# A change to a kernel

A Trainium2 kernel in raw Bass. Each change is traced through the code before it is run; then its result is given, and at the end why.

## The inputs

From the reference program:

~~~python
kernel_name = 'mk_adj_ffn_d4_adj_256_5ec9c3'
~~~

The reference program's inputs, by name, type and shape:

~~~text
x: float32 [1024, 256]
adj: int32 [1024, 1024]
L0_gnn_neigh: float32 [1024, 256]
L0_gnn_edge_emb: float32 [100000, 32]
L0_gnn_Wx1: float32 [256, 32]
L0_gnn_bx1: float32 [32]
L0_gnn_Wx2: float32 [32, 32]
L0_gnn_bx2: float32 [32]
L0_gnn_Wn1: float32 [256, 32]
L0_gnn_bn1: float32 [32]
L0_gnn_Wn2: float32 [32, 32]
L0_gnn_bn2: float32 [32]
L0_gnn_We: float32 [32, 32]
L0_gnn_be: float32 [32]
L0_gnn_Wv: float32 [256, 128]
L0_gnn_bv: float32 [128]
L0_gnn_Wfe: float32 [32, 128]
L0_gnn_bfe: float32 [128]
L0_gnn_Wfx: float32 [256, 128]
L0_gnn_bfx: float32 [128]
L0_ffn_gate_w: float32 [256, 16]
L0_ffn_gate_b: float32 [16]
L0_ffn_w1: float32 [16, 256, 512]
L0_ffn_b1: float32 [16, 512]
L0_ffn_w2: float32 [16, 512, 256]
L0_ffn_b2: float32 [16, 256]
L0_ffn_gamma: float32 [256]
L0_ffn_beta: float32 [256]
L1_gnn_W: float32 [256, 256]
L1_gnn_a_src: float32 [4, 64]
L1_gnn_a_dst: float32 [4, 64]
L1_ffn_gate_w: float32 [256, 8]
L1_ffn_gate_b: float32 [8]
L1_ffn_W1: float32 [8, 256, 512]
L1_ffn_b1: float32 [8, 512]
L1_ffn_W2: float32 [8, 512, 256]
L1_ffn_b2: float32 [8, 256]
L2_gnn_w1: float32 [256, 256]
L2_gnn_w2: float32 [256, 256]
L2_gnn_w3: float32 [256, 256]
L2_gnn_bias: float32 [256]
L2_ffn_Wr: float32 [256, 8]
L2_ffn_W1s: float32 [256, 1024]
L2_ffn_b1s: float32 [1024]
L2_ffn_W2s: float32 [1024, 256]
L2_ffn_b2s: float32 [256]
L2_ffn_W1p: float32 [8, 256, 1024]
L2_ffn_b1p: float32 [8, 1024]
L2_ffn_W2p: float32 [8, 1024, 256]
L2_ffn_b2p: float32 [8, 256]
L3_gnn_W: float32 [256, 256]
L3_gnn_a: float32 [512, 1]
L3_gnn_wtrans: float32 [512, 256]
L3_ffn_gate_w: float32 [256, 16]
L3_ffn_gate_b: float32 [16]
L3_ffn_w1: float32 [16, 256, 512]
L3_ffn_w2: float32 [16, 256, 512]
L3_ffn_w3: float32 [16, 512, 256]
~~~

## The kernel

This version passes the check below. Parts that the changes do not touch are left out, as marked.

~~~python
import concourse.bass as bass
from concourse import mybir
from contextlib import ExitStack
P = 128
N = 1024
NT = N // P
D = 256
DC = D // P
EPS = 1e-5
MASKED = -1e30
UN = 4
def build(nc, A, out, stop=99):
    F32, BF16, I32, U32 = mybir.dt.float32, mybir.dt.bfloat16, mybir.dt.int32, mybir.dt.uint32
    F32R = mybir.dt.float32r
    ALU, ACT, AX = mybir.AluOpType, mybir.ActivationFunctionType, mybir.AxisListType
# ... lines 16 to 20 left out
    xn_rows = nc.dram_tensor("xn_rows", [N, D], F32, kind="Internal").ap()
# ... lines 22 to 24 left out
    with top:
# ... lines 26 to 28 left out
        xn = keep("xn", [P, NT, D + 1])
        xnT = keep("xnT", [P, DC, N])
        neg = keep("neg", [P, NT, N])
        ident = keep("ident", [P, P])
        ones_b = keep("ones_b", [P, P], BF16)
        before_b = keep("before_b", [P, P], BF16)
        iota_128 = keep("iota_128", [P, NT])
        iota_un = keep("iota_un", [P, NT])
        before_e = keep("before_e", [P, 16, 16])
# ... lines 38 to 41 left out
        wts = keep("wts", [P, 2, NT])
        etab = keep("etab", [1, 32], I32)
        more = keep("more", [1, 1], I32)
        table = keep("table", [P, 32], U32)
        dest = keep("dest", [P, 32], U32)
        own = keep("own", [P, 32])
        iota_row = keep("iota_row", [P, P])
        iota_p = keep("iota_p", [P, 1])
        pair_row = keep("pair_row", [P, 2, NT])
# ... lines 51 to 56 left out
            def sb(self, name, shape, dt=F32):
                return self.ctx.enter_context(nc.sbuf_tensor(f"{self.name}_{name}", shape, dt))
            def ps(self, name, shape, dt=F32):
                return self.ctx.enter_context(nc.psum_tensor(f"{self.name}_{name}", shape, dt))
            def sem(self, name):
                sems.append(nc.alloc_semaphore(f"{self.name}_{name}"))
                return sems[-1]
            def block(self):
                return self.ctx.enter_context(nc.Block(no_gpsimd_drain=True))
            def __exit__(self, *a):
                return self.ctx.__exit__(*a)
        def linker(eng, sem):
            count = [0]
            def link(ins):
                count[0] += 1
                ins.then_inc(sem, 1)
                eng.wait_ge(sem, count[0])
            return link
        def bc(ap, shape):
            return ap.to_broadcast(shape)
        def norm_gpsimd(pool, var_ready, rstd_ready):
            pool.wait_ge(var_ready, 1)
            nc.gpsimd.tensor_scalar(mean_var[:, :, 1:2], mean_var[:, :, 1:2], EPS, None, ALU.add)\
                .then_inc(rstd_ready, 1)
            pool.wait_ge(rstd_ready, 1)
            nc.gpsimd.tensor_tensor(rstd[:, :, :], mean_var[:, :, 1:2], power[:, :, :], ALU.pow)\
                .then_inc(rstd_ready, 1)
# ... lines 84 to 102 left out
        def norm_scalar(act, tps, tp_ready, xnT_ready):
            for t in range(NT):
                act.wait_ge(tp_ready, t + 1)
                nc.scalar.activation(xnT[:, :, t * P:(t + 1) * P], tps[t % len(tps)][:, :, :], ACT.Copy)\
                    .then_inc(xnT_ready, 1)
# ... lines 108 to 110 left out
            loaded, made, made_v = ph.sem("loaded"), ph.sem("made"), ph.sem("made_v")
            block = ph.block()
            @block.sync
            def _(sp):
                sp.dma_start(x[:, :, :], A["x"].rearrange("(t p) d -> p t d", p=P)).then_inc(loaded, 16)
                sp.dma_start(neighT[:, :, :], A["neighT"].rearrange("(c p) n -> p c n", p=P))\
                    .then_inc(neigh_loaded, 16)
                sp.wait_ge(loaded, 16)
# ... lines 119 to 159 left out
            exped, weighed, finished = ph.sem("exped"), ph.sem("weighed"), ph.sem("finished")
# ... lines 161 to 238 left out
                def turn(u):
                    pe.wait_ge(shifted, u + 1)
                    for hf in range(2):
                        if u >= 2:
                            pe.wait_ge(exped, 2 * (u - 2) + hf + 1)
                        for c in range(hf * NT // 2, (hf + 1) * NT // 2):
                            ins = nc.tensor.transpose(tp[u % 2][:, c, :], lm[u % 2][:, c * P:(c + 1) * P],
                                                      ident[:, :])
                        ins.then_inc(turned, 1)
# ... lines 248 to 268 left out
        def graph0():
            HID, OUT, ED = 32, 128, 32
            with Phase("g0") as ph:
# ... lines 272 to 277 left out
                with Phase("p0") as pp:
# ... lines 279 to 297 left out
                    loaded = pp.sem("loaded")
                    var_ready, rstd_ready = pp.sem("var_ready"), pp.sem("rstd_ready")
                    xn_ready, tp_ready, xnT_ready = pp.sem("xn"), pp.sem("tp"), pp.sem("xnT")
                    vd, mm, copied, tanhed = pp.sem("vd"), pp.sem("mm"), pp.sem("copied"), pp.sem("tanhed")
# ... lines 302 to 311 left out
                    ALL = 16 * len(loads)
                    @blk.sync
                    def _(sp):
                        for dst, src in loads:
                            sp.dma_start(dst, src).then_inc(loaded, 16)
                        for t in range(NT):
                            sp.dma_start(adj[:, t, :], A["adj"][t * P:(t + 1) * P, :]).then_inc(adj_loaded[t], 16)
                        sp.wait_ge(loaded, ALL)
                        sp.wait_ge(neigh_loaded, 16)
# ... lines 321 to 362 left out
                    def _(pool):
                        norm_gpsimd(pool, var_ready, rstd_ready)
# ... lines 365 to 407 left out
                S = ph.ps("S", [P, 2, 512])
# ... lines 409 to 432 left out
        def graph1():
            H, DH, SLOPE = 4, 64, 0.2
            with Phase("g1") as ph:
# ... lines 436 to 439 left out
                with Phase("p1") as pp:
# ... lines 441 to 445 left out
                    tps = [pp.ps(f"tps{n}", [P, DC, P]) for n in range(2)]
                    ps = [pp.ps(f"ps{n}", [P, 512]) for n in range(4)]
                    loaded, zeroed = pp.sem("loaded"), pp.sem("zeroed")
                    var_ready, rstd_ready = pp.sem("var_ready"), pp.sem("rstd_ready")
                    xn_ready, tp_ready, xnT_ready = pp.sem("xn"), pp.sem("tp"), pp.sem("xnT")
                    vd, mm, copied, spread = pp.sem("vd"), pp.sem("mm"), pp.sem("copied"), pp.sem("spread")
                    blk = pp.block()
                    ALL = 16 * (1 + 2 * H)
                    @blk.sync
                    def _(sp):
                        sp.dma_start(w[:, :, :], A["L1_gnn_WT"].rearrange("(c p) n -> p c n", p=P)).then_inc(loaded, 16)
                        sp.wait_ge(zeroed, 1)
                        for h in range(H):
                            part = slice(h % 2 * DH, (h % 2 + 1) * DH)
                            sp.dma_start(a_src[part, h // 2, h:h + 1], A["L1_gnn_a_src"][h, :].unsqueeze(1))\
                                .then_inc(loaded, 16)
                            sp.dma_start(a_dst[part, h, :], A["L1_gnn_a_dst"][h, :].unsqueeze(1)).then_inc(loaded, 16)
                        sp.wait_ge(loaded, ALL)
# ... lines 464 to 498 left out
                    def _(pool):
                        norm_gpsimd(pool, var_ready, rstd_ready)
                    @blk.scalar
                    def _(act):
                        norm_scalar(act, tps, tp_ready, xnT_ready)
# ... lines 504 to 545 left out
        def graph2():
            KINDS = 3
            with Phase("g2") as ph:
# ... lines 549 to 555 left out
                tps = [ph.ps(f"tps{n}", [P, DC, P]) for n in range(2)]
                psh = [ph.ps(f"psh{n}", [P, KINDS + 1, D]) for n in range(2)]
                pso = [ph.ps(f"pso{n}", [P, D]) for n in range(2)]
                loaded, vd, mm, split = ph.sem("loaded"), ph.sem("vd"), ph.sem("mm"), ph.sem("split")
                adjT_loaded = [ph.sem(f"adjT_loaded{n}") for n in range(2)]
                masked, summed, added = ph.sem("masked"), ph.sem("summed"), ph.sem("added")
                var_ready, rstd_ready = ph.sem("var_ready"), ph.sem("rstd_ready")
                xn_ready, tp_ready, xnT_ready = ph.sem("xn"), ph.sem("tp"), ph.sem("xnT")
# ... lines 564 to 605 left out
                def _(pool):
                    norm_gpsimd(pool, var_ready, rstd_ready)
                @block.scalar
                def _(act):
                    norm_scalar(act, tps, tp_ready, xnT_ready)
                    for t in range(NT):
                        act.wait_ge(cut, t + 1)
                        nc.scalar.activation(high[:, t, :, :], first12[t % 2][:, :, :], ACT.Copy).then_inc(rounded, 1)
# ... lines 614 to 646 left out
        def graph3():
            SLOPE = 0.2
            with Phase("g3") as ph:
# ... lines 650 to 653 left out
                with Phase("p3") as pp:
# ... lines 655 to 658 left out
                    tps = [pp.ps(f"tps{n}", [P, DC, P]) for n in range(2)]
                    ps = [pp.ps(f"ps{n}", [P, 512]) for n in range(4)]
                    loaded = pp.sem("loaded")
                    var_ready, rstd_ready = pp.sem("var_ready"), pp.sem("rstd_ready")
                    xn_ready, tp_ready, xnT_ready = pp.sem("xn"), pp.sem("tp"), pp.sem("xnT")
                    vd, mm, copied, spread = pp.sem("vd"), pp.sem("mm"), pp.sem("copied"), pp.sem("spread")
                    blk = pp.block()
                    @blk.sync
                    def _(sp):
                        sp.dma_start(w[:, :, :], A["L3_gnn_W"].rearrange("(c p) n -> p c n", p=P)).then_inc(loaded, 16)
                        sp.dma_start(a[:, :, :, :].rearrange("p k c o -> p (k c o)"),
                                     A["L3_gnn_aT"]).then_inc(loaded, 16)
                        sp.wait_ge(loaded, 32)
# ... lines 672 to 698 left out
                    def _(pool):
                        norm_gpsimd(pool, var_ready, rstd_ready)
                    @blk.scalar
                    def _(act):
                        norm_scalar(act, tps, tp_ready, xnT_ready)
                    @blk.vector
                    def _(dve):
# ... lines 706 to 708 left out
                        nc.vector.tensor_copy(a2b[:, :, :], bc(a[:, 1, :, :], [P, DC, P])).then_inc(spread, 1)
# ... lines 710 to 738 left out
                tp = [ph.ps(f"tp{n}", [P, K4, P]) for n in range(2)]
                pz = [ph.ps(f"pz{n}", [P, D]) for n in range(2)]
                loaded, turned, hpT_ready, mm = ph.sem("loaded"), ph.sem("turned"), ph.sem("hpT_ready"), ph.sem("mm")
                low_ready, ex_ready, done, vd = ph.sem("low_ready"), ph.sem("ex_ready"), ph.sem("done"), ph.sem("vd")
                block = ph.block()
                @block.sync
                def _(sp):
                    sp.dma_start(wt[:, :, :], A["L3_gnn_wtrans"].rearrange("(k p) n -> p k n", p=P)).then_inc(loaded, 16)
                    sp.wait_ge(loaded, 16)
                @block.tensor
                def _(pe):
                    def turn(t):
                        if t >= 2:
                            pe.wait_ge(hpT_ready, t - 1)
                        for k in range(K4):
                            ins = nc.tensor.transpose(tp[t % 2][:, k, :], hp[:, t, k // DC, k % DC * P:(k % DC + 1) * P],
                                                      ident[:, :])
                        ins.then_inc(turned, 1)
                    turn(0)
                    pe.wait_ge(loaded, 16)
# ... lines 759 to 769 left out
                def _(act):
                    for t in range(NT + 1):
                        if t < NT:
# ... lines 773 to 775 left out
                            nc.scalar.activation(hpT[:, t % 2, :, :], tp[t % 2][:, :, :], ACT.Copy).then_inc(hpT_ready, 1)
# ... lines 777 to 781 left out
                def _(dve):
                    link = linker(dve, vd)
                    for t in range(NT):
                        dve.wait_ge(mm, t + 1)
                        nc.vector.tensor_scalar(low[:, t % 2, :], pz[t % 2][:, :], 0.0, None, ALU.min).then_inc(low_ready, 1)
                        dve.wait_ge(ex_ready, t + 1)
                        link(nc.vector.scalar_tensor_tensor(out=z[:, t % 2, :], in0=pz[t % 2][:, :], scalar=0.0,
# ... lines 789 to 975 stand in the diff
                  for t in range(NT)]
            y_loaded = [ph.sem(f"y_loaded{t}") for t in range(NT)]
            var_ready, rstd_ready = ph.sem("var_ready"), ph.sem("rstd_ready")
            loaded, vd, stored, ready = ph.sem("loaded"), ph.sem("vd"), ph.sem("stored"), ph.sem("ready")
            if post_norm:
                z = ph.sb("z", [P, NT, D])
                gamma, beta = ph.sb("gamma", [P, D]), ph.sb("beta", [P, D])
            def load(sp):
# ... lines 984 to 986 left out
                if post_norm:
                    for dst, name in ((gamma, "L0_ffn_gamma"), (beta, "L0_ffn_beta")):
                        sp.dma_start(dst[:, :], A[name].unsqueeze(0).to_broadcast([P, D])).then_inc(loaded, 16)
                    sp.wait_ge(loaded, 32)
                if final:
                    o_v = out.rearrange("(t p) d -> p t d", p=P)
                    for t in range(NT):
                        sp.wait_ge(ready, t + 1)
                        sp.dma_start(o_v[:, t, :], x[:, t, :]).then_inc(stored, 16)
                    sp.wait_ge(stored, 16 * NT)
# ... lines 997 to 999 left out
            def add(dve):
                link = linker(dve, vd)
                for t in range(NT):
# ... lines 1003 to 1009 left out
                    nc.vector.scalar_tensor_tensor(out=acc, in0=yg[t][:, 1, :], scalar=wts[:, 1, t:t + 1],
                                                   in1=acc, op0=ALU.mult, op1=ALU.add).then_inc(ready, 1)
                if post_norm:
# ... lines 1013 to 1018 left out
                    ins.then_inc(var_ready, 1)
                    dve.wait_ge(var_ready, 1)
                    dve.wait_ge(loaded, 32)
# ... lines 1022 to 1026 left out
                    dve.wait_ge(rstd_ready, 2)
                    for t in range(NT):
                        ins = nc.vector.scalar_tensor_tensor(
                            out=z[:, t, :], in0=z[:, t, :], scalar=rstd[:, t, :], in1=beta[:, :],
                            op0=ALU.mult, op1=ALU.add)
# ... lines 1032 to 1038 stand in the diff
            FC = F // P
# ... lines 1040 to 1046 stand in the diff
                xs = [ph.sb(f"xs{n}", [P, D]) for n in range(UN)]
                ys = [ph.sb(f"ys{n}", [P, D]) for n in range(UN)]
                idx = [ph.sb(f"idx{n}", [P, 1], U32) for n in range(UN)]
                to = [ph.sb(f"to{n}", [P, 1], U32) for n in range(UN)]
                xsT = [ph.sb(f"xsT{n}", [P, DC, P]) for n in range(2)]
                hT = [xnT[:, n, 0:F].rearrange("p (f q) -> p f q", q=P) for n in range(2)]
                h_hi, h_lo = ([ph.sb(f"{k}{n}", [P, FC, P], F32R) for n in range(2)] for k in ("h_hi", "h_lo"))
                w2_hi, w2_lo = ([ph.sb(f"{k}{n}", [P, FC * D], F32R) for n in range(2)] for k in ("w2_hi", "w2_lo"))
# ... lines 1055 to 1063 stand in the diff
                y_stored = [ph.sem(f"y_stored{n}") for n in range(UN)]
                idx_ready, to_ready = ph.sem("idx_ready"), ph.sem("to_ready")
# ... lines 1066 to 1068 left out
                combine_load, combine_rstds, combine_add = combine(ph, shared, post_norm, final, w1)
                block = ph.block()
# ... lines 1071 to 1076 stand in the diff
                            step(i, b)
                    with eng.Fori(2, T // UN) as i:
                        with eng.If(i < further + 2):
# ... lines 1080 to 1084 left out
                def early(i, b, n):
                    return isinstance(i, int) and UN * i + b < n
                @block.sync
                def _(sp):
                    def step(i, b):
# ... lines 1090 to 1098 left out
                        sp.dma_start(w2[b][:, :], w2_v[bass.ds(e, 1), :, :].rearrange("a p c -> (a p) c"), **other)\
                            .then_inc(w2_loaded[b], 16)
# ... lines 1101 to 1106 stand in the diff
                @block.gpsimd
                def _(pool):
                    def store(i, b, signal):
                        t = UN * i + b
                        pool.wait_ge(y_ready, t + 1)
                        nc.gpsimd.tensor_copy(to[b][:, :], dest[:, bass.ds(t, 1)]).then_inc(to_ready, 1)
# ... lines 1113 to 1117 left out
                    def load(i, b):
                        t = UN * i + b
                        if not early(i, b, UN):
                            pool.wait_ge(turned, t - UN + 1)
                            pool.wait_ge(xs_loaded[b], 16 * i)
                        if isinstance(i, int) and t < first:
                            pool.dma_start(xs[b][:, :], xn_rows[t * P:(t + 1) * P, :]).then_inc(xs_loaded[b], 16)
                            return
                        nc.gpsimd.tensor_copy(idx[b][:, :], table[:, bass.ds(t - first, 1)]).then_inc(idx_ready, 1)
                        pool.wait_ge(idx_ready, t - first + 1)
                        pool.nop(nofuse=True)
                        pool.indirect_dma_start(out=xs[b][:, :], out_offset=None, in_=xn_rows[:, :],
                                                in_offset=bass.IndirectOffsetOnAxis(ap=idx[b][:, :], axis=0))\
                            .then_inc(xs_loaded[b], 16)
                    def step(i, b):
# ... lines 1133 to 1138 stand in the diff
                        store(last, b, last_stored)
                    combine_rstds(pool)
                @block.tensor
                def _(pe):
                    def turn(i, b):
                        t = UN * i + b
                        pe.wait_ge(xs_loaded[b], 16 * (i + 1))
                        if not early(i, b, 2):
                            pe.wait_ge(xsT_ready, t - 1)
                        for c in range(DC):
                            ins = nc.tensor.transpose(pT[b % 2][:, c, :], xs[b][:, c * P:(c + 1) * P], ident[:, :])
                        ins.then_inc(turned, 1)
# ... lines 1151 to 1174 left out
                    def step(i, b):
                        turn(i, b)
                        if not early(i, b, 1):
# ... lines 1178 to 1183 stand in the diff
                    fall(last, UN - 1)
                @block.scalar
                def _(act):
                    def step(i, b):
# ... lines 1188 to 1198 left out
                        else:
                            if not early(i, b, 2):
                                act.wait_ge(h_split, t - 1)
                            for f in range(FC):
                                b1 = w1[b][:, DC * F + f:DC * F + f + 1]
                                ins = nc.scalar.activation(hT[b % 2][:, f, :], pH[b % 2][:, f, :],
                                                           ACT.Relu if kind == "relu" else ACT.Gelu, bias=b1)
# ... lines 1206 to 1211 stand in the diff
                    def copy(i, b):
                        t = UN * i + b
                        dve.wait_ge(turned, t + 1)
                        if not early(i, b, 2):
                            dve.wait_ge(h_summed, t - 1)
                        nc.vector.tensor_copy(xsT[b % 2][:, :, :], pT[b % 2][:, :, :]).then_inc(xsT_ready, 1)
                    def product(i, b):
# ... lines 1219 to 1222 left out
                        nc.vector.tensor_tensor(hT[b % 2], sg[b % 2][:, :, :], pH[b % 2][:, FC:2 * FC, :],
                                                ALU.mult).then_inc(h_ready, 1)
                    def split_w2(i, b):
                        dve.wait_ge(w2_rounded, UN * i + b + 1)
                        nc.vector.tensor_tensor(w2_lo[b % 2][:, :], w2[b][:, :], w2_hi[b % 2][:, :].bitcast(F32),
                                                ALU.subtract).then_inc(w2_split, 1)
                    def split_h(i, b):
                        dve.wait_ge(h_rounded, UN * i + b + 1)
                        nc.vector.tensor_tensor(h_lo[b % 2][:, :, :], hT[b % 2], h_hi[b % 2][:, :, :].bitcast(F32),
                                                ALU.subtract).then_inc(h_split, 1)
# ... lines 1233 to 1242 left out
                    def step(i, b):
                        copy(i, b)
                        if not early(i, b, 1):
                            split_w2(*before(i, b, 1))
                            if kind == "silu":
                                product(*before(i, b, 1))
# ... lines 1249 to 1254 stand in the diff
                        product(last, UN - 1)
                    split_h(last, UN - 1)
# ... lines 1257 to 1259 left out
        def early_out():
            with Phase("early") as ph:
                stored = ph.sem("stored")
                block = ph.block()
                @block.sync
                def _(sp):
# ... lines 1266 to 1273 stand in the diff
                  graph1,
                  lambda: ffn(1, 8, 512, "gelu", "L1_ffn_gate_w", "L1_ffn_gate_b", all_probs=True),
                  graph2,
                  lambda: ffn(2, 8, 1024, "gelu", "L2_ffn_Wr", None, shared=1),
# ... lines 1278 to 1316 left out
def kernel(**inputs):
# ... lines 1318 to 1322 left out
    A = {n: nc.dram_tensor(n + "_in", v.shape, mybir.dt.from_np(v.dtype), kind="ExternalInput").ap()
# ... lines 1324 to 1328 left out
~~~

## The check

Each version is built for the chip and then run in the instruction-level simulator with its race detector on. The run must end, and the outputs must be finite and agree with the reference within bounds. A version can fail by a data race, a semaphore race, a deadlock, NaN or inf, wrong values, a read of memory that it has not written, or a refusal by the build. The simulator fills memory that was never written with NaN and refuses most reads of bytes that still belong to an earlier tile.

## Change 1, to the kernel above

~~~diff
--- before.py
+++ after.py
@@ -789,187 +789,179 @@
                                                             in1=ex[:, t % 2, :], op0=ALU.max, op1=ALU.add))
                         nc.vector.scalar_tensor_tensor(out=x[:, t, :], in0=z[:, t % 2, :], scalar=-1.0, in1=x[:, t, :],
                                                        op0=ALU.add, op1=ALU.add).then_inc(done, 1)
-        def gate(L, E, gw_name, gb_name, all_probs, shared):
+        def gate(ph, L, E, gw_name, gb_name, all_probs, shared, tps, room):
             first = NT if shared else 0
             T = loop_tiles(E, first)
             R = T - first
-            with Phase(f"r{L}") as ph:
-                gw = ph.sb("gw", [P, DC, E])
-                gb = ph.sb("gb", [P, E])
-                lg = ph.sb("lg", [P, NT, E])
-                ez = ph.sb("ez", [P, NT, E])
-                v8 = ph.sb("v8", [P, NT, 8])
-                i8 = ph.sb("i8", [P, NT, 8], U32)
-                idx = ph.sb("idx", [P, NT, 2])
-                oh = ph.sb("oh", [P, 2, NT, E])
-                both = ph.sb("both", [P, NT, E], BF16)
-                cnt = ph.sb("cnt", [P, E, 1])
-                over = ph.sb("over", [P, E, NT])
-                tiles = ph.sb("tiles", [P, E])
-                prev = ph.sb("prev", [P, E, E])
-                base = ph.sb("base", [P, E])
-                upto = ph.sb("upto", [P, E])
-                rank = ph.sb("rank", [P, NT, E])
-                prod = ph.sb("prod", [P, 2, NT, E])
-                posf = ph.sb("posf", [P, 2, NT])
-                pos = ph.sb("pos", [P, 2, NT], U32)
-                row_f, none = ph.sb("row_f", [P, R]), ph.sb("none", [P, R])
-                row_i = ph.sb("row_i", [P, R], U32)
-                slot_i, tile_i = ph.sb("slot_i", [P, 2 * NT], U32), ph.sb("tile_i", [P, 2 * NT], U32)
-                slot_f, tile_f = ph.sb("slot_f", [P, 2 * NT, 1]), ph.sb("tile_f", [P, 2 * NT, 1])
-                on_slot = ph.sb("on_slot", [P, 2 * NT, P], BF16)
-                on_tile = ph.sb("on_tile", [P, 2 * NT, R])
-                token = ph.sb("token", [P, 2 * NT, 2, R], BF16)
-                tokens = ph.sb("tokens", [P, 2, R])
-                past = ph.sb("past", [1, R, E])
-                et = ph.sb("et", [1, R])
-                used = ph.sb("used", [1, NT])
-                usedf = ph.sb("usedf", [1, 1])
-                den = ph.sb("den", [P, 3, NT])
-                tps = [ph.ps(f"tps{n}", [P, DC, P]) for n in range(4)]
-                psl = ph.ps("psl", [P, NT, E])
-                psr = ph.ps("psr", [P, NT, E])
-                psc = ph.ps("psc", [P, E])
-                pst = ph.ps("pst", [P, 2, R])
-                loaded, vd, mm, exped = ph.sem("loaded"), ph.sem("vd"), ph.sem("mm"), ph.sem("exped")
-                onehot, placed, centred = ph.sem("onehot"), ph.sem("placed"), ph.sem("centred")
-                stored = ph.sem("stored")
-                var_ready, rstd_ready = ph.sem("var_ready"), ph.sem("rstd_ready")
-                xn_ready, tp_ready, xnT_ready = ph.sem("xn"), ph.sem("tp"), ph.sem("xnT")
-                block = ph.block()
-                ALL = 32 if gb_name else 16
-                @block.sync
-                def _(sp):
-                    sp.dma_start(gw[:, :, :], A[gw_name].rearrange("(c p) n -> p c n", p=P)).then_inc(loaded, 16)
-                    if gb_name:
-                        sp.dma_start(gb[:, :], A[gb_name].unsqueeze(0).to_broadcast([P, E])).then_inc(loaded, 16)
-                    sp.wait_ge(xn_ready, NT)
-                    sp.dma_start(xn_rows.rearrange("(t p) d -> p t d", p=P), xn[:, :, 0:D]).then_inc(stored, 16)
-                    sp.wait_ge(stored, 16)
-                @block.tensor
-                def _(pe):
-                    def turn(t):
-                        pe.wait_ge(xn_ready, t + 1)
-                        if t >= 4:
-                            pe.wait_ge(xnT_ready, t - 3)
-                        for c in range(DC):
-                            ins = nc.tensor.transpose(tps[t % 4][:, c, :], xn[:, t, c * P:(c + 1) * P], ident[:, :])
-                        ins.then_inc(tp_ready, 1)
-                    for t in range(3):
-                        turn(t)
-                    pe.wait_ge(loaded, ALL)
-                    for t in range(NT):
-                        if t + 3 < NT:
-                            turn(t + 3)
-                        pe.wait_ge(xnT_ready, t + 1)
-                        for c in range(DC):
-                            ins = nc.tensor.matmul(psl[:, t, :], xnT[:, c, t * P:(t + 1) * P], gw[:, c, :],
-                                                   start=(c == 0), stop=(c == DC - 1))
-                    ins.then_inc(mm, 1)
-                    pe.wait_ge(onehot, 1)
-                    for t in range(NT):
-                        for q in range(t + 1):
-                            nc.tensor.matmul(psr[:, t, :], (before_b if q == t else ones_b)[:, :], both[:, q, :],
-                                             start=(q == 0), stop=(q == t))
-                    for q in range(NT):
-                        ins = nc.tensor.matmul(psc[:, :], ones_b[:, :], both[:, q, :], start=(q == 0), stop=(q == NT - 1))
-                    ins.then_inc(mm, 1)
-                    pe.wait_ge(placed, 1)
-                    for q in range(2 * NT):
-                        ins = nc.tensor.matmul(pst[:, :, :], on_slot[:, q, :], token[:, q, :, :],
-                                               start=(q == 0), stop=(q == 2 * NT - 1))
-                    ins.then_inc(mm, 1)
-                @block.scalar
-                def _(act):
-                    norm_scalar(act, tps, tp_ready, xnT_ready)
-                    act.wait_ge(centred, 1)
-                    nc.scalar.activation(ez[:, :, :], ez[:, :, :], ACT.Exp)
-                    nc.scalar.activation(den[:, 0, :], den[:, 0, :], ACT.Exp).then_inc(exped, 1)
-                @block.gpsimd
-                def _(pool):
-                    norm_gpsimd(pool, var_ready, rstd_ready)
-                @block.vector
-                def _(dve):
-                    link = linker(dve, vd)
-                    norm_vector(dve, link, var_ready, rstd_ready, xn_ready)
-                    dve.wait_ge(mm, 1)
-                    dve.wait_ge(loaded, ALL)
-                    if gb_name:
-                        link(nc.vector.tensor_tensor(lg[:, :, :], psl[:, :, :], bc(gb[:, :].unsqueeze(1), [P, NT, E]),
-                                                     ALU.add))
-                    else:
-                        link(nc.vector.tensor_copy(lg[:, :, :], psl[:, :, :]))
-                    for t in range(NT):
-                        ins = nc.vector.max(out=v8[:, t, :], in_=lg[:, t, :])
-                    link(ins)
-                    for t in range(NT):
-                        ins = nc.vector.max_index(out=i8[:, t, :], in_max=v8[:, t, :], in_values=lg[:, t, :])
-                    link(ins)
-                    link(nc.vector.tensor_copy(idx[:, :, :], i8[:, :, 0:2]))
-                    for k in range(2):
-                        ins = nc.vector.tensor_tensor(oh[:, k, :, :], bc(iota_row[:, 0:E].unsqueeze(1), [P, NT, E]),
-                                                      bc(idx[:, :, k:k + 1], [P, NT, E]), ALU.is_equal)
-                    link(ins)
-                    nc.vector.tensor_tensor(both[:, :, :], oh[:, 0, :, :], oh[:, 1, :, :], ALU.add).then_inc(onehot, 1)
-                    nc.vector.tensor_tensor(ez[:, :, :], lg[:, :, :], bc(v8[:, :, 0:1], [P, NT, E]), ALU.subtract)
-                    nc.vector.tensor_tensor(den[:, 0, :], v8[:, :, 1], v8[:, :, 0], ALU.subtract).then_inc(centred, 1)
-                    dve.wait_ge(exped, 1)
-                    if all_probs:
-                        link(nc.vector.tensor_reduce(den[:, 1, :], ez[:, :, :], AX.X, ALU.add))
-                    else:
-                        link(nc.vector.tensor_scalar(den[:, 1, :], den[:, 0, :], 1.0, None, ALU.add))
-                    link(nc.vector.reciprocal(wts[:, 0, :], den[:, 1, :]))
-                    nc.vector.tensor_tensor(wts[:, 1, :], den[:, 0, :], wts[:, 0, :], ALU.mult)
-                    dve.wait_ge(mm, 2)
-                    link(nc.vector.tensor_copy(cnt[:, :, 0], psc[:, :]))
-                    link(nc.vector.tensor_tensor(over[:, :, :], bc(cnt[:, :, :], [P, E, NT]),
-                                                 bc(iota_128[:, :].unsqueeze(1), [P, E, NT]), ALU.is_gt))
-                    link(nc.vector.tensor_reduce(tiles[:, :], over[:, :, :], AX.X, ALU.add))
-                    link(nc.vector.tensor_tensor(prev[:, :, :], bc(tiles[:, :].unsqueeze(1), [P, E, E]),
-                                                 before_e[:, 0:E, 0:E], ALU.mult))
-                    link(nc.vector.tensor_reduce(base[:, :], prev[:, :, :], AX.X, ALU.add))
-                    nc.vector.tensor_tensor(upto[:, :], base[:, :], tiles[:, :], ALU.add)
-                    link(nc.vector.scalar_tensor_tensor(out=rank[:, :, :], in0=bc(base[:, :].unsqueeze(1), [P, NT, E]),
-                                                        scalar=float(P), in1=psr[:, :, :], op0=ALU.mult, op1=ALU.add))
-                    for k in range(2):
-                        ins = nc.vector.tensor_tensor(prod[:, k, :, :], oh[:, k, :, :], rank[:, :, :], ALU.mult)
-                    link(ins)
-                    link(nc.vector.tensor_reduce(posf[:, :, :], prod[:, :, :, :], AX.X, ALU.add))
-                    link(nc.vector.tensor_copy(pos[:, :, :], posf[:, :, :]))
-                    pairs = pos[:, :, :].rearrange("p k t -> p (k t)")
-                    nc.vector.tensor_scalar(slot_i[:, :], pairs, P - 1, None, ALU.bitwise_and)
-                    link(nc.vector.tensor_scalar(tile_i[:, :], pairs, P.bit_length() - 1, None, ALU.logical_shift_right))
-                    nc.vector.tensor_copy(slot_f[:, :, 0], slot_i[:, :])
-                    link(nc.vector.tensor_copy(tile_f[:, :, 0], tile_i[:, :]))
-                    link(nc.vector.tensor_tensor(on_tile[:, :, :], bc(iota_row[:, 0:R].unsqueeze(1), [P, 2 * NT, R]),
-                                                 bc(tile_f[:, :, :], [P, 2 * NT, R]), ALU.is_equal))
-                    nc.vector.tensor_tensor(token[:, :, 0, :], on_tile[:, :, :],
-                                            bc(pair_row[:, :, :].rearrange("p k t -> p (k t)").unsqueeze(2), [P, 2 * NT, R]),
-                                            ALU.mult)
-                    nc.vector.tensor_scalar(token[:, :, 1, :], on_tile[:, :, :], iota_p[:, :], None, ALU.mult)
-                    nc.vector.tensor_tensor(on_slot[:, :, :], bc(iota_row[:, :].unsqueeze(1), [P, 2 * NT, P]),
-                                            bc(slot_f[:, :, :], [P, 2 * NT, P]), ALU.is_equal).then_inc(placed, 1)
-                    link(nc.vector.tensor_tensor(past[:, :, :], bc(upto[0:1, :].unsqueeze(1), [1, R, E]),
-                                                 bc(iota_row[0:1, 0:R].unsqueeze(2), [1, R, E]), ALU.is_le))
-                    link(nc.vector.tensor_reduce(et[:, :], past[:, :, :], AX.X, ALU.add))
-                    if shared:
-                        nc.vector.memset(etab[0:1, 0:first], E)
-                        nc.vector.tensor_copy(dest[:, 0:first], own[:, 0:first])
-                    nc.vector.tensor_scalar(etab[0:1, first:T], et[:, :], float(E - 1), None, ALU.min)
-                    link(nc.vector.tensor_scalar(used[:, :], iota_un[0:1, :], float(first), upto[0:1, E - 1:E],
-                                                 ALU.subtract, ALU.is_lt))
-                    link(nc.vector.tensor_reduce(usedf[:, :], used[:, :], AX.X, ALU.add))
-                    nc.vector.tensor_scalar(more[:, :], usedf[:, :], -2.0, None, ALU.add)
-                    dve.wait_ge(mm, 3)
-                    link(nc.vector.tensor_copy(tokens[:, :, :], pst[:, :, :]))
-                    link(nc.vector.scalar_tensor_tensor(out=row_f[:, :], in0=tokens[:, 0, :], scalar=float(P),
-                                                        in1=tokens[:, 1, :], op0=ALU.mult, op1=ALU.add))
-                    nc.vector.tensor_scalar(none[:, :], row_f[:, :], 0.0, None, ALU.is_equal)
-                    link(nc.vector.tensor_scalar(row_f[:, :], row_f[:, :], -float(P), 0.0, ALU.add, ALU.max))
-                    nc.vector.tensor_copy(row_i[:, :], row_f[:, :])
-                    link(nc.vector.tensor_tensor(none[:, :], none[:, :], own[:, first:T], ALU.mult))
-                    nc.vector.tensor_scalar(table[:, 0:R], row_i[:, :], N - 1, None, ALU.bitwise_and)
-                    nc.vector.tensor_tensor(dest[:, first:T], none[:, :], row_f[:, :], ALU.add)
+            gw = ph.sb("gw", [P, DC, E])
+            gb = ph.sb("gb", [P, E])
+            lg = ph.sb("lg", [P, NT, E])
+            ez = ph.sb("ez", [P, NT, E])
+            v8 = ph.sb("v8", [P, NT, 8])
+            i8 = ph.sb("i8", [P, NT, 8], U32)
+            idx = ph.sb("idx", [P, NT, 2])
+            oh = ph.sb("oh", [P, 2, NT, E])
+            both = ph.sb("both", [P, NT, E], BF16)
+            cnt = ph.sb("cnt", [P, E, 1])
+            over = ph.sb("over", [P, E, NT])
+            tiles = ph.sb("tiles", [P, E])
+            prev = ph.sb("prev", [P, E, E])
+            base = ph.sb("base", [P, E])
+            upto = ph.sb("upto", [P, E])
+            rank = ph.sb("rank", [P, NT, E])
+            prod = ph.sb("prod", [P, 2, NT, E])
+            posf = ph.sb("posf", [P, 2, NT])
+            pos = ph.sb("pos", [P, 2, NT], U32)
+            row_f, none = ph.sb("row_f", [P, R]), ph.sb("none", [P, R])
+            row_i = ph.sb("row_i", [P, R], U32)
+            slot_i, tile_i = ph.sb("slot_i", [P, 2 * NT], U32), ph.sb("tile_i", [P, 2 * NT], U32)
+            slot_f, tile_f = ph.sb("slot_f", [P, 2 * NT, 1]), ph.sb("tile_f", [P, 2 * NT, 1])
+            on_slot = ph.sb("on_slot", [P, 2 * NT, P], BF16)
+            on_tile = ph.sb("on_tile", [P, 2 * NT, R])
+            token = ph.sb("token", [P, 2 * NT, 2, R], BF16)
+            tokens = ph.sb("tokens", [P, 2, R])
+            past = ph.sb("past", [1, R, E])
+            et = ph.sb("et", [1, R])
+            used = ph.sb("used", [1, NT])
+            usedf = ph.sb("usedf", [1, 1])
+            den = ph.sb("den", [P, 3, NT])
+            psl = room[0][:, 0:NT * E].rearrange("p (t e) -> p t e", e=E)
+            psr = room[0][:, NT * E:2 * NT * E].rearrange("p (t e) -> p t e", e=E)
+            psc = room[1][:, 0:E]
+            pst = room[1][:, E:E + 2 * R].rearrange("p (k r) -> p k r", r=R)
+            loaded, vd, mm, exped = ph.sem("loaded"), ph.sem("vd"), ph.sem("mm"), ph.sem("exped")
+            onehot, placed, centred = ph.sem("onehot"), ph.sem("placed"), ph.sem("centred")
+            stored, tiles_known, rows_known = ph.sem("stored"), ph.sem("tiles_known"), ph.sem("rows_known")
+            var_ready, rstd_ready = ph.sem("var_ready"), ph.sem("rstd_ready")
+            xn_ready, tp_ready, xnT_ready = ph.sem("xn"), ph.sem("tp"), ph.sem("xnT")
+            ALL = 32 if gb_name else 16
+            def load_part(sp):
+                sp.dma_start(gw[:, :, :], A[gw_name].rearrange("(c p) n -> p c n", p=P)).then_inc(loaded, 16)
+                if gb_name:
+                    sp.dma_start(gb[:, :], A[gb_name].unsqueeze(0).to_broadcast([P, E])).then_inc(loaded, 16)
+                sp.wait_ge(xn_ready, NT)
+                sp.dma_start(xn_rows.rearrange("(t p) d -> p t d", p=P), xn[:, :, 0:D]).then_inc(stored, 16)
+            def tensor_part(pe):
+                def turn(t):
+                    pe.wait_ge(xn_ready, t + 1)
+                    if t >= 4:
+                        pe.wait_ge(xnT_ready, t - 3)
+                    for c in range(DC):
+                        ins = nc.tensor.transpose(tps[t % 4][:, c, :], xn[:, t, c * P:(c + 1) * P], ident[:, :])
+                    ins.then_inc(tp_ready, 1)
+                for t in range(3):
+                    turn(t)
+                pe.wait_ge(loaded, ALL)
+                for t in range(NT):
+                    if t + 3 < NT:
+                        turn(t + 3)
+                    pe.wait_ge(xnT_ready, t + 1)
+                    for c in range(DC):
+                        ins = nc.tensor.matmul(psl[:, t, :], xnT[:, c, t * P:(t + 1) * P], gw[:, c, :],
+                                               start=(c == 0), stop=(c == DC - 1))
+                ins.then_inc(mm, 1)
+                pe.wait_ge(onehot, 1)
+                for t in range(NT):
+                    for q in range(t + 1):
+                        nc.tensor.matmul(psr[:, t, :], (before_b if q == t else ones_b)[:, :], both[:, q, :],
+                                         start=(q == 0), stop=(q == t))
+                for q in range(NT):
+                    ins = nc.tensor.matmul(psc[:, :], ones_b[:, :], both[:, q, :], start=(q == 0), stop=(q == NT - 1))
+                ins.then_inc(mm, 1)
+                pe.wait_ge(placed, 1)
+                for q in range(2 * NT):
+                    ins = nc.tensor.matmul(pst[:, :, :], on_slot[:, q, :], token[:, q, :, :],
+                                           start=(q == 0), stop=(q == 2 * NT - 1))
+                ins.then_inc(mm, 1)
+            def scalar_part(act):
+                norm_scalar(act, tps, tp_ready, xnT_ready)
+                act.wait_ge(centred, 1)
+                nc.scalar.activation(ez[:, :, :], ez[:, :, :], ACT.Exp)
+                nc.scalar.activation(den[:, 0, :], den[:, 0, :], ACT.Exp).then_inc(exped, 1)
+            def pool_part(pool):
+                norm_gpsimd(pool, var_ready, rstd_ready)
+            def vector_part(dve):
+                link = linker(dve, vd)
+                norm_vector(dve, link, var_ready, rstd_ready, xn_ready)
+                dve.wait_ge(mm, 1)
+                dve.wait_ge(loaded, ALL)
+                if gb_name:
+                    link(nc.vector.tensor_tensor(lg[:, :, :], psl[:, :, :], bc(gb[:, :].unsqueeze(1), [P, NT, E]),
+                                                 ALU.add))
+                else:
+                    link(nc.vector.tensor_copy(lg[:, :, :], psl[:, :, :]))
+                for t in range(NT):
+                    ins = nc.vector.max(out=v8[:, t, :], in_=lg[:, t, :])
+                link(ins)
+                for t in range(NT):
+                    ins = nc.vector.max_index(out=i8[:, t, :], in_max=v8[:, t, :], in_values=lg[:, t, :])
+                link(ins)
+                link(nc.vector.tensor_copy(idx[:, :, :], i8[:, :, 0:2]))
+                for k in range(2):
+                    ins = nc.vector.tensor_tensor(oh[:, k, :, :], bc(iota_row[:, 0:E].unsqueeze(1), [P, NT, E]),
+                                                  bc(idx[:, :, k:k + 1], [P, NT, E]), ALU.is_equal)
+                link(ins)
+                nc.vector.tensor_tensor(both[:, :, :], oh[:, 0, :, :], oh[:, 1, :, :], ALU.add).then_inc(onehot, 1)
+                nc.vector.tensor_tensor(ez[:, :, :], lg[:, :, :], bc(v8[:, :, 0:1], [P, NT, E]), ALU.subtract)
+                nc.vector.tensor_tensor(den[:, 0, :], v8[:, :, 1], v8[:, :, 0], ALU.subtract).then_inc(centred, 1)
+                dve.wait_ge(exped, 1)
+                if all_probs:
+                    link(nc.vector.tensor_reduce(den[:, 1, :], ez[:, :, :], AX.X, ALU.add))
+                else:
+                    link(nc.vector.tensor_scalar(den[:, 1, :], den[:, 0, :], 1.0, None, ALU.add))
+                link(nc.vector.reciprocal(wts[:, 0, :], den[:, 1, :]))
+                nc.vector.tensor_tensor(wts[:, 1, :], den[:, 0, :], wts[:, 0, :], ALU.mult)
+                dve.wait_ge(mm, 2)
+                link(nc.vector.tensor_copy(cnt[:, :, 0], psc[:, :]))
+                link(nc.vector.tensor_tensor(over[:, :, :], bc(cnt[:, :, :], [P, E, NT]),
+                                             bc(iota_128[:, :].unsqueeze(1), [P, E, NT]), ALU.is_gt))
+                link(nc.vector.tensor_reduce(tiles[:, :], over[:, :, :], AX.X, ALU.add))
+                link(nc.vector.tensor_tensor(prev[:, :, :], bc(tiles[:, :].unsqueeze(1), [P, E, E]),
+                                             before_e[:, 0:E, 0:E], ALU.mult))
+                link(nc.vector.tensor_reduce(base[:, :], prev[:, :, :], AX.X, ALU.add))
+                nc.vector.tensor_tensor(upto[:, :], base[:, :], tiles[:, :], ALU.add)
+                link(nc.vector.scalar_tensor_tensor(out=rank[:, :, :], in0=bc(base[:, :].unsqueeze(1), [P, NT, E]),
+                                                    scalar=float(P), in1=psr[:, :, :], op0=ALU.mult, op1=ALU.add))
+                for k in range(2):
+                    ins = nc.vector.tensor_tensor(prod[:, k, :, :], oh[:, k, :, :], rank[:, :, :], ALU.mult)
+                link(ins)
+                link(nc.vector.tensor_reduce(posf[:, :, :], prod[:, :, :, :], AX.X, ALU.add))
+                link(nc.vector.tensor_copy(pos[:, :, :], posf[:, :, :]))
+                pairs = pos[:, :, :].rearrange("p k t -> p (k t)")
+                nc.vector.tensor_scalar(slot_i[:, :], pairs, P - 1, None, ALU.bitwise_and)
+                link(nc.vector.tensor_scalar(tile_i[:, :], pairs, P.bit_length() - 1, None, ALU.logical_shift_right))
+                nc.vector.tensor_copy(slot_f[:, :, 0], slot_i[:, :])
+                link(nc.vector.tensor_copy(tile_f[:, :, 0], tile_i[:, :]))
+                link(nc.vector.tensor_tensor(on_tile[:, :, :], bc(iota_row[:, 0:R].unsqueeze(1), [P, 2 * NT, R]),
+                                             bc(tile_f[:, :, :], [P, 2 * NT, R]), ALU.is_equal))
+                nc.vector.tensor_tensor(token[:, :, 0, :], on_tile[:, :, :],
+                                        bc(pair_row[:, :, :].rearrange("p k t -> p (k t)").unsqueeze(2), [P, 2 * NT, R]),
+                                        ALU.mult)
+                nc.vector.tensor_scalar(token[:, :, 1, :], on_tile[:, :, :], iota_p[:, :], None, ALU.mult)
+                nc.vector.tensor_tensor(on_slot[:, :, :], bc(iota_row[:, :].unsqueeze(1), [P, 2 * NT, P]),
+                                        bc(slot_f[:, :, :], [P, 2 * NT, P]), ALU.is_equal).then_inc(placed, 1)
+                link(nc.vector.tensor_tensor(past[:, :, :], bc(upto[0:1, :].unsqueeze(1), [1, R, E]),
+                                             bc(iota_row[0:1, 0:R].unsqueeze(2), [1, R, E]), ALU.is_le))
+                link(nc.vector.tensor_reduce(et[:, :], past[:, :, :], AX.X, ALU.add))
+                if shared:
+                    nc.vector.memset(etab[0:1, 0:first], E)
+                    nc.vector.tensor_copy(dest[:, 0:first], own[:, 0:first])
+                nc.vector.tensor_scalar(etab[0:1, first:T], et[:, :], float(E - 1), None, ALU.min)
+                link(nc.vector.tensor_scalar(used[:, :], iota_un[0:1, :], float(first), upto[0:1, E - 1:E],
+                                             ALU.subtract, ALU.is_lt))
+                link(nc.vector.tensor_reduce(usedf[:, :], used[:, :], AX.X, ALU.add))
+                nc.vector.tensor_scalar(more[:, :], usedf[:, :], -2.0, None, ALU.add).then_inc(tiles_known, 1)
+                dve.wait_ge(mm, 3)
+                link(nc.vector.tensor_copy(tokens[:, :, :], pst[:, :, :]))
+                link(nc.vector.scalar_tensor_tensor(out=row_f[:, :], in0=tokens[:, 0, :], scalar=float(P),
+                                                    in1=tokens[:, 1, :], op0=ALU.mult, op1=ALU.add))
+                nc.vector.tensor_scalar(none[:, :], row_f[:, :], 0.0, None, ALU.is_equal)
+                link(nc.vector.tensor_scalar(row_f[:, :], row_f[:, :], -float(P), 0.0, ALU.add, ALU.max))
+                nc.vector.tensor_copy(row_i[:, :], row_f[:, :])
+                link(nc.vector.tensor_tensor(none[:, :], none[:, :], own[:, first:T], ALU.mult))
+                nc.vector.tensor_scalar(table[:, 0:R], row_i[:, :], N - 1, None, ALU.bitwise_and)
+                nc.vector.tensor_tensor(dest[:, first:T], none[:, :], row_f[:, :], ALU.add).then_inc(rows_known, 1)
+            return load_part, pool_part, tensor_part, scalar_part, vector_part, tiles_known, rows_known, stored
         def combine(ph, shared, post_norm, final, room):
             K = 3 if shared else 2
             yg = [room[t % UN][:, t // UN * K * D:(t // UN + 1) * K * D].rearrange("p (k d) -> p k d", d=D)
@@ -1032,7 +1024,7 @@
                     link(ins)
                     nc.vector.tensor_tensor(x[:, :, :], x[:, :, :], z[:, :, :], ALU.add)
             return load, rstds, add
-        def experts(L, E, F, kind, shared, w1_name, w2_name, b2_name, post_norm, final):
+        def experts(L, E, F, kind, gw_name, gb_name, all_probs, shared, w1_name, w2_name, b2_name, post_norm, final):
             first = NT if shared else 0
             T = loop_tiles(E, first)
             EN = E + shared
@@ -1040,7 +1032,14 @@
             up = 2 if kind == "silu" else 1
             W1C = up * DC * F + (0 if kind == "silu" else FC)
             LEAST = (first + 2 * N // P) // UN
-            with Phase(f"e{L}") as ph:
+            with Phase(f"r{L}") as pr, Phase(f"e{L}") as ph:
+                banks = [pr.ps(f"bank{n}", [P, 2, D]) for n in range(4)]
+                pT = [bank[:, 0, :].rearrange("p (c q) -> p c q", q=P) for bank in banks[:2]]
+                pY = [bank[:, 0, :] for bank in banks[2:]]
+                tps = [bank[:, 0, :].rearrange("p (c q) -> p c q", q=P) for bank in banks]
+                room = [bank[:, 1, :] for bank in banks[:2]]
+                gate_load, gate_rstds, gate_tensor, gate_scalar, gate_vector, tiles_known, rows_known, rows_stored = \
+                    gate(pr, L, E, gw_name, gb_name, all_probs, shared, tps, room)
                 w1 = [ph.sb(f"w1{n}", [P, W1C]) for n in range(UN)]
                 w2 = [ph.sb(f"w2{n}", [P, FC * D]) for n in range(UN)]
                 b2 = [ph.sb(f"b2{n}", [P, D]) for n in range(UN)] if b2_name else None
@@ -1055,9 +1054,7 @@
                 h_rounded, h_split = ph.sem("h_rounded"), ph.sem("h_split")
                 w2_rounded, w2_split = ph.sem("w2_rounded"), ph.sem("w2_split")
                 sg = [ph.sb(f"sg{n}", [P, FC, P]) for n in range(2)] if kind == "silu" else None
-                pT = [ph.ps(f"pT{n}", [P, DC, P]) for n in range(2)]
                 pH = [ph.ps(f"pH{n}", [P, up * FC, P]) for n in range(2)]
-                pY = [ph.ps(f"pY{n}", [P, D]) for n in range(2)]
                 xs_loaded = [ph.sem(f"xs_loaded{n}") for n in range(UN)]
                 w1_loaded = [ph.sem(f"w1_loaded{n}") for n in range(UN)]
                 w2_loaded = [ph.sem(f"w2_loaded{n}") for n in range(UN)]
@@ -1071,6 +1068,7 @@
                 w1_v, w2_v = A[w1_name], A[w2_name]
                 W2_INC = 32 if b2_name else 16
                 def loop(eng, step):
+                    eng.wait_ge(tiles_known, 1)
                     further = eng.value_load(more[0:1, 0:1], min_val=LEAST - 2, max_val=T // UN - 2)
                     for i in range(2):
                         for b in range(UN):
@@ -1101,6 +1099,9 @@
                         if b2_name:
                             sp.dma_start(b2[b][:, :], A[b2_name][bass.ds(e, 1), :].to_broadcast([P, D]), **other)\
                                 .then_inc(w2_loaded[b], 16)
+                        if early(i, b, 1):
+                            sp.wait_ge(xs_loaded[0], 16)
+                    gate_load(sp)
                     loop(sp, step)
                     sp.wait_ge(last_stored, 16 * UN)
                     combine_load(sp)
@@ -1133,6 +1134,9 @@
                         load(i, b)
                         if not early(i, b, UN + 1):
                             store(*before(i, b, UN + 1), y_stored[(b - 1) % UN])
+                    gate_rstds(pool)
+                    pool.wait_ge(rows_known, 1)
+                    pool.wait_ge(rows_stored, 16)
                     last = loop(pool, step)
                     store(last - 1, UN - 1, y_stored[UN - 1])
                     for b in range(UN):
@@ -1178,6 +1182,7 @@
                             rise(*before(i, b, 1))
                         if not early(i, b, 2):
                             fall(*before(i, b, 2))
+                    gate_tensor(pe)
                     last = loop(pe, step)
                     rise(last, UN - 1)
                     fall(last, UN - 2)
@@ -1206,6 +1211,7 @@
                             ins.then_inc(h_ready, 1)
                         act.wait_ge(h_ready, t + 1)
                         nc.scalar.activation(h_hi[b % 2][:, :, :], hT[b % 2], ACT.Copy).then_inc(h_rounded, 1)
+                    gate_scalar(act)
                     loop(act, step)
                 @block.vector
                 def _(dve):
@@ -1249,6 +1255,7 @@
                             split_h(*before(i, b, 1))
                         if not early(i, b, 2):
                             end(*before(i, b, 2))
+                    gate_vector(dve)
                     last = loop(dve, step)
                     split_w2(last, UN - 1)
                     if kind == "silu":
@@ -1266,8 +1273,7 @@
                     sp.dma_start(out.rearrange("(t p) d -> p t d", p=P), x[:, :, :]).then_inc(stored, 16)
                     sp.wait_ge(stored, 16)
         def ffn(L, E, F, kind, gw, gb, b2=True, all_probs=False, shared=0, post_norm=False, final=False):
-            gate(L, E, gw, gb, all_probs, shared)
-            experts(L, E, F, kind, shared, f"w1_{L}", f"w2_{L}", f"b2_{L}" if b2 else None,
+            experts(L, E, F, kind, gw, gb, all_probs, shared, f"w1_{L}", f"w2_{L}", f"b2_{L}" if b2 else None,
                     post_norm, final)
         halves = [graph0,
                   lambda: ffn(0, 16, 512, "relu", "L0_ffn_gate_w", "L0_ffn_gate_b", post_norm=True),
~~~

### Trace

1. The hunks, in order.
- `gate` loses its Phase and block and returns five per-engine parts. `tps` is passed in; `psl`, `psr` become views of `room[0]`, and `psc`, `pst` views of `room[1]`. New semaphores are `tiles_known` (on the `more` write) and `rows_known` (on the `dest` write). `sp.wait_ge(stored, 16)` is removed.
- `experts` takes the gate's arguments.
- Phases `r{L}` and `e{L}` are open together. Four PSUM tensors `bank{n}` [P, 2, D] carry `pT`, `pY`, `tps` in half 0 and `room` in half 1 of banks 0 and 1.
- The separate `pT` and `pY` allocations go.
- `loop` starts with `eng.wait_ge(tiles_known, 1)`.
- SP: `gate_load(sp)` before the loop; `wait_ge(xs_loaded[0], 16)` at t=0.
- Pool: `gate_rstds`, then waits on `rows_known` and `rows_stored`.
- PE, ACT, DVE: the gate part before each loop.
- `ffn` drops the `gate` call.

2. PSUM space. Each `bank` is 2·256·4 = 2048 bytes, so four banks. `pH` is [P, up·FC, P]: F=512 gives FC=4, 2 KiB, or 4 KiB with up=2; F=1024 gives FC=8, 4 KiB. Two buffers take at most four banks for the printed layers. The total is 8, as before, when `pT` and `pY` were four tensors. `room` holds 256 columns. With E=16, `psl` is 0:128 and `psr` is 128:256, an exact fit. `pst` needs E+2R ≤ 256; `table` has 32 columns, so R ≤ 32 and 16+64 = 80 fits.

3. SBUF space. The gate's tiles now live beside the expert tiles. For layer 2 (E=8, R at most 24): `on_slot` 4096, `on_tile` 1536, `token` 1536, and small tiles, about 12 KiB. Expert side, F=1024: `w1` 4·2056·4 = 32896, `w2` 32768, `b2` up to 4096, `xs`+`ys` 8192, `xsT` 2048, `h_hi`/`h_lo` 16384, `w2_hi`/`w2_lo` 32768, total 129152. Printed keeps: `xn` 8224, `xnT` 8192, `neg` 32768, about 3 KiB more, about 51 KiB. The sum is near 189 KiB before `x` and the keeps of lines 38 to 41, which are left out. The total cannot be formed; a refusal is possible but not shown.

4. Does an engine read a bank while PE writes it? The Trainium skill, "PSUM — Partial Sum Buffer", states that two engines touching one bank × quadrant at once collide, even on disjoint columns, and that the guard must go by bank. `tps[0]` is bank 0 half 0, `psl` is bank 0 half 1, and both span all 128 partitions. ACT's `norm_scalar` reads `tps[t % 4]` after `tp_ready ≥ t+1`, so it reads bank 0 at t=0 and t=4.

5. PE order with numbers. `turn(0..2)` come first.
- t=0: `turn(3)`, wait `xnT_ready ≥ 1`, matmuls into `psl[:, 0, :]`. ACT's copy 0 from bank 0 has completed, so this is ordered.
- t=1: `turn(4)` waits `xn_ready ≥ 5` and `xnT_ready ≥ 1`, transposes into bank 0 half 0, and raises `tp_ready` to 5. PE then waits only `xnT_ready ≥ 2` and writes `psl[:, 1, :]` in bank 0.
- ACT is released for copy 4, a read of bank 0, once `tp_ready` is 5 and copies 1 to 3 are through its queue.
- t=2: `turn(5)`, wait `xnT_ready ≥ 3`, write `psl[:, 2, :]`, bank 0.
- t=3: `turn(6)`, wait `xnT_ready ≥ 4`, write `psl[:, 3, :]`, bank 0. The value 4 is reached when copy 3 completes, which is the moment ACT moves on to copy 4.
- t=4: `turn(7)`, wait `xnT_ready ≥ 5`; copy 4 is done, and t=4 to 7 are ordered.

6. Is there any edge between copy 4 and the matmuls of t=1, 2, 3? In the direction from PE to ACT, the last increment ACT waits on is `tp_ready` = 5, attached to the `turn(4)` transpose, which precedes all three groups. In the other direction, PE waits for `xnT_ready ≥ 5` only at t=4. Neither side waits for the other. A TensorE write and a ScalarE read of bank 0 are unordered in the code on every schedule. Before the change `psl` was its own PSUM tensor; now it shares `bank0` with `tps[0]`. This is a bank conflict in layer 0's gate, and in every later one.

7. Written-bits in the shared banks. Each `psl[:, t, :]` group is two adjacent matmuls, `start=(c == 0)`, with no transpose between them. The transposes and later `start` matmuls clear bits only, so finished sums stay. The `psr` groups run one after another, each opening with `start=(q == 0)`. `psc` and `pst` likewise. No open group loses its bits, so values are unharmed by this.

8. DVE against PE in the gate. DVE reads `psl` after `mm ≥ 1`, through `link`; `psr` is written after `onehot`, which comes later. DVE reads `psc` and `psr` after `mm ≥ 2`, both linked; `pst` is written after `placed`. ACT's last read, copy 7 of bank 3, and copy 5 of bank 1 are done by PE's wait `xnT_ready ≥ 8`. These orders hold.

9. Gate end against loop start. DVE reads `pst` in bank 1 after `mm ≥ 3`, later than `tiles_known`. PE's first loop write into `pT[1]` (bank 1) waits `xs_loaded[1] ≥ 16`. That load is issued by Pool after `pool.wait_ge(rows_known, 1)`, and `rows_known` rides on the last DVE instruction, after the linked copy of `pst`. The chain closes it. `pY` in banks 2 and 3 is written later still.

10. Waits lost with the block. `stored` is now waited by Pool (`rows_stored`, 16) before any read of `xn_rows`. `more` and `etab` are guarded by `tiles_known`; the `etab` write is followed by two linked DVE instructions before that increment. `table` is written by the instruction just before the one carrying `rows_known`, without an increment of its own. The Trainium skill, "PSUM — Partial Sum Buffer", calls the VectorE queue strict FIFO, which is an order of issue; on completion order there it does not say. This stays a lesser open point, later in time. `hT` aliases `xnT`: its first write follows `rows_known` through `xs_loaded`, after `mm` reached 3, so the gate's reads of `xnT` are complete.

11. Deadlock? SP waits `xs_loaded[0] ≥ 16` at t=0. Pool's `load(0, 0)` needs `rows_known` and `rows_stored`, both produced by gate parts that precede the loops, and the `xn_rows` store is issued in `gate_load` before SP's loop. No cycle. A wait for 16 on a semaphore with one DMA in flight is unambiguous at that point, since the next load on `xs[0]` waits on `turned`; the increments are ordered by `pool.wait_ge(xs_loaded[b], 16 * i)`.

12. Semaphores of both phases are named with different prefixes, `r{L}_` and `e{L}_`, so `loaded`, `vd`, `var_ready` do not clash. How they are freed is in lines left out.

13. Weighing. The bank 0 conflict of steps 5 and 6 follows from printed lines alone, exists on every schedule, and comes early in the first gate. A build refusal for SBUF would come earlier but cannot be shown. The `table` point is later and only possible. The forecast is a data race: ACT's copy from `tps[0]` at t=4 against PE's matmuls into `psl` in the same bank.

Verdict before the run: it fails with a data race (chance of passing: 17 in 100).

### Result

The version failed with a data race.

~~~text
PsumBankConflict: PSUM bank conflict (core 0): Activation READ(r0_bank0) and the earlier PE WRITE(r0_bank0) both use PSUM bank 0, partitions 0-31, and nothing orders them: the earlier instruction is PE instruction #237 and engine Activation is only synchronized with PE instructions through #227.
Prior Instruction I-1802 :  PE Matmult out=[dt.float32@r0_bank0_set+304:[[512, 128], [1, 16]]] in=[dt.float32@r0_gw_set+16:[[32, 128], [1, 16]], dt.float32@xnT_set+1408:[[2048, 128], [1, 128]]] start_tensor_calc=False stop_tensor_calc=True tile_size=(128, 128) tile_position=(0, 0) 
Current Instruction I-2313 : ACT Activation wait:S[r0_tp]>=5 out=[dt.float32@xnT_set+512:[[2048, 128], [1024, 2], [1, 128]]] in=[dt.float32@r0_bank0_set:[[512, 128], [1, 256]], 0, 1, 0] func=ActivationFunctionType.Copy  update:S[r0_xnT]++1
~~~

## Trying a fix

Steps 5 and 6 found this. The message's PE Matmult writes `r0_bank0` at +304, which is 256 + 3·16, so it is `psl[:, 3, :]`. The Activation at `r0_tp` >= 5 is copy 4, reading `tps[0]`. PE must see copy 4 complete before its `psl` writes after `turn(4)`.

~~~diff
--- before.py
+++ after.py
@@ -856,5 +856,5 @@
                     if t + 3 < NT:
                         turn(t + 3)
-                    pe.wait_ge(xnT_ready, t + 1)
+                    pe.wait_ge(xnT_ready, min(t + 4, NT))
                     for c in range(DC):
                         ins = nc.tensor.matmul(psl[:, t, :], xnT[:, c, t * P:(t + 1) * P], gw[:, c, :],
~~~

At t=1 PE now waits for `xnT_ready` 5, so copy 4 ends before `psl[:, 1, :]` is written; `psl[:, 0, :]` precedes `tp_ready` 5. Each wait counts only copies whose transposes PE has already issued, and `min` caps it at 8, so no deadlock arises. `psc` and `pst` come after every copy. No space is added. The remaining risk lies in later phases the first stop hid, such as left-out loop lines; the printed handovers look ordered. Chance of passing: 80 in 100.

The patched version passed the check.

The pass confirms that PE's wait for copy 4 removes the reported conflict and that no later check fails; the patched version was not run on a chip. It adds more order than needed: from t=1 to 3 a count of 5 suffices, while t=0 now waits for 4 and later turns for more. Some overlap of copies and matmuls is given up. Rotating `tps` over banks 1 to 3 would be another place to mend.

## Why change 1 failed

The Trainium skill, "PSUM — Partial Sum Buffer", gives the rule: a guard must go by bank × quadrant, even for disjoint columns. Before the change `psl` was its own PSUM tensor, likely in its own bank.

By that page a chip is harmed too when the two overlap: `PSUM_COLLISION`, status 1004, and mostly wrong data for the reader. Overlap is possible: if `turn(6)` is already issued, the end of copy 3 releases both copy 4 and the t=3 matmuls. How early `turn(6)` comes depends on `xn_ready`, which DVE raises in left-out lines, and no chip run was made.

The trace in hindsight. The forecast was right, and steps 5 and 6 decided it.

Step 2's "The total is 8" holds for 4 KiB `pH` only; layers 0 and 1 use 4 + 2 = 6 banks. Its "as before" guessed one bank per tensor.

Step 3's space doubt is settled: the build accepted the kernel. Step 10's `table` doubt stands unchanged in the patched version; the simulator accepts it, which settles nothing about the chip. Step 10's `hT` order and step 12 rested on left-out lines.

To carry over. When a change packs two PSUM buffers into halves of one bank, list every engine's access to the whole bank and find an order, by one semaphore edge or a chain of them, for each cross-engine pair that touches the same 32-partition quadrant of it. Waits written for separate tensors may not cover the new neighbour.
